# Layer-one epilogue of the mobility GNN pipelined in two half-chunks, with node scaling shared by ScalarE and VectorE and the layer norm applied on VectorE

A Trainium2 kernel in raw Bass, reviewed for correctness before it was run.

## The reference

~~~python
import numpy as np
import jax
import jax.numpy as jnp
def _softmax(x, axis=-1):
    return jax.nn.softmax(x, axis=axis)
def _gelu(x):
    return jax.nn.gelu(x, approximate=True)
def _silu(x):
    return jax.nn.silu(x)
def _sigmoid(x):
    return jax.nn.sigmoid(x)
def _layernorm(x, axis=-1, eps=1e-05):
    m = jnp.mean(x, axis=axis, keepdims=True)
    v = jnp.var(x, axis=axis, keepdims=True)
    return (x - m) / jnp.sqrt(v + eps)
def _scatter_add(tgt, idx, src, axis=0):
    return tgt.at[idx].add(src)
def _segment_sum(src, seg, n):
    return jax.ops.segment_sum(src, seg, n)
kernel_name = 'mk_adj_resnorm_d2_adj_r2_8b7bb7'
def setup_inputs(seed: int=0):
    np.random.seed(seed)
    _w = jnp.asarray
    def _rec_inputs():
        import jax
        import jax.numpy as jnp
        _gk = jax.random.key(seed)
        x = -0.0005207 + 1.001 * jax.random.normal(jax.random.fold_in(_gk, 1), (4096, 128), jnp.float32)
        _w = (1.0 + jnp.arange(4096, dtype=jnp.float32)) ** (-0.5)
        _w = _w / _w.mean()
        _pij = jnp.clip(0.00195312 * _w[:, None] * _w[None, :], 0.0, 1.0)
        _a = jax.random.uniform(jax.random.fold_in(_gk, 2), (4096, 4096)) < _pij
        _a = jnp.logical_or(_a, jnp.eye(4096, dtype=bool))
        _af = _a.astype(jnp.float32)
        _af = _af * jax.random.uniform(jax.random.fold_in(_gk, 3), (4096, 4096), jnp.float32, 0.05, 1)
        adj = _af
        return (x, adj)
    x, adj = _rec_inputs()
    def _L0_gnn_setup():
        import jax, jax.numpy as jnp
        import numpy as np
        N = 4096
        D = 128
        L = 3
        def _cxin_conv(x, a, eps, W, b):
            ax = a @ x
            h = ax + (1.0 + eps[0]) * ax
            for i in range(L):
                h = jax.nn.relu(h @ W[i].T + b[i])
            return h
        key = jax.random.key(seed)
        ks = jax.random.split(key, 8)
        s = 1.0 / np.sqrt(D)
        return {'x1': jax.random.normal(ks[0], (N, D), jnp.float32), 'x2': jax.random.normal(ks[1], (N, D), jnp.float32), 'G1': jax.random.uniform(ks[2], (N, N), jnp.float32), 'G2': jax.random.uniform(ks[3], (N, N), jnp.float32), 'eps1': jnp.zeros((1,), jnp.float32), 'eps2': jnp.zeros((1,), jnp.float32), 'W1': jax.random.normal(ks[4], (L, D, D), jnp.float32) * s, 'b1': jnp.zeros((L, D), jnp.float32), 'W2': jax.random.normal(ks[5], (L, D, D), jnp.float32) * s, 'b2': jnp.zeros((L, D), jnp.float32), 'Wm': jax.random.normal(ks[6], (D, 2 * D), jnp.float32) * (1.0 / np.sqrt(2 * D)), 'bm': jnp.zeros((D,), jnp.float32)}
    _L0_gnn_all = _L0_gnn_setup()
    _L0_gnn_in = {k: v for k, v in _L0_gnn_all.items() if k in ('x2', 'eps1', 'eps2', 'W1', 'b1', 'W2', 'b2', 'Wm', 'bm')}
    del _L0_gnn_all
    def _L1_gnn_setup():
        import jax, jax.numpy as jnp
        import numpy as np
        THRESH = 1e-06
        EPS = 1e-08
        LN_EPS = 1e-05
        def _layer(h, M, W_in, b_in, W_out, b_out, W_self, b_self, gamma, beta):
            A = M / (jnp.sum(M, axis=0, keepdims=True) + EPS)
            mask = A > THRESH
            W = jnp.where(mask, A, 0.0)
            T = h @ W_in + b_in
            weighted_sum = jnp.einsum('ji,jd->id', W, T)
            weight_sum = jnp.sum(W, axis=0)
            has_edge = jnp.any(mask, axis=0)
            agg = jnp.where(has_edge[:, None], weighted_sum / (weight_sum[:, None] + EPS), T)
            agg = agg @ W_out + b_out
            out = agg + (h @ W_self + b_self)
            mu = jnp.mean(out, axis=-1, keepdims=True)
            var = jnp.mean(jnp.square(out - mu), axis=-1, keepdims=True)
            out = (out - mu) * jax.lax.rsqrt(var + LN_EPS) * gamma + beta
            return out
        key = jax.random.key(seed)
        ks = jax.random.split(key, 16)
        N, D_IN, D_H, D_OUT = (4096, 128, 256, 128)
        s = 0.05
        return {'node_features': jax.random.normal(ks[0], (N, D_IN), jnp.float32), 'mobility_matrix': jax.random.uniform(ks[1], (N, N), jnp.float32), 'W_in1': jax.random.normal(ks[2], (D_IN, D_H)) * s, 'b_in1': jnp.zeros((D_H,)), 'W_out1': jax.random.normal(ks[3], (D_H, D_H)) * s, 'b_out1': jnp.zeros((D_H,)), 'W_self1': jax.random.normal(ks[4], (D_IN, D_H)) * s, 'b_self1': jnp.zeros((D_H,)), 'g1': jnp.ones((D_H,)), 'be1': jnp.zeros((D_H,)), 'W_in2': jax.random.normal(ks[5], (D_H, D_OUT)) * s, 'b_in2': jnp.zeros((D_OUT,)), 'W_out2': jax.random.normal(ks[6], (D_OUT, D_OUT)) * s, 'b_out2': jnp.zeros((D_OUT,)), 'W_self2': jax.random.normal(ks[7], (D_H, D_OUT)) * s, 'b_self2': jnp.zeros((D_OUT,)), 'g2': jnp.ones((D_OUT,)), 'be2': jnp.zeros((D_OUT,))}
    _L1_gnn_all = _L1_gnn_setup()
    _L1_gnn_in = {k: v for k, v in _L1_gnn_all.items() if k in ('W_in1', 'b_in1', 'W_out1', 'b_out1', 'W_self1', 'b_self1', 'g1', 'be1', 'W_in2', 'b_in2', 'W_out2', 'b_out2', 'W_self2', 'b_self2', 'g2', 'be2')}
    del _L1_gnn_all
    return {'x': x, 'adj': adj, 'L0_gnn_x2': _L0_gnn_in['x2'], 'L0_gnn_eps1': _L0_gnn_in['eps1'], 'L0_gnn_eps2': _L0_gnn_in['eps2'], 'L0_gnn_W1': _L0_gnn_in['W1'], 'L0_gnn_b1': _L0_gnn_in['b1'], 'L0_gnn_W2': _L0_gnn_in['W2'], 'L0_gnn_b2': _L0_gnn_in['b2'], 'L0_gnn_Wm': _L0_gnn_in['Wm'], 'L0_gnn_bm': _L0_gnn_in['bm'], 'L1_gnn_W_in1': _L1_gnn_in['W_in1'], 'L1_gnn_b_in1': _L1_gnn_in['b_in1'], 'L1_gnn_W_out1': _L1_gnn_in['W_out1'], 'L1_gnn_b_out1': _L1_gnn_in['b_out1'], 'L1_gnn_W_self1': _L1_gnn_in['W_self1'], 'L1_gnn_b_self1': _L1_gnn_in['b_self1'], 'L1_gnn_g1': _L1_gnn_in['g1'], 'L1_gnn_be1': _L1_gnn_in['be1'], 'L1_gnn_W_in2': _L1_gnn_in['W_in2'], 'L1_gnn_b_in2': _L1_gnn_in['b_in2'], 'L1_gnn_W_out2': _L1_gnn_in['W_out2'], 'L1_gnn_b_out2': _L1_gnn_in['b_out2'], 'L1_gnn_W_self2': _L1_gnn_in['W_self2'], 'L1_gnn_b_self2': _L1_gnn_in['b_self2'], 'L1_gnn_g2': _L1_gnn_in['g2'], 'L1_gnn_be2': _L1_gnn_in['be2']}
def reference(x, adj, L0_gnn_x2, L0_gnn_eps1, L0_gnn_eps2, L0_gnn_W1, L0_gnn_b1, L0_gnn_W2, L0_gnn_b2, L0_gnn_Wm, L0_gnn_bm, L1_gnn_W_in1, L1_gnn_b_in1, L1_gnn_W_out1, L1_gnn_b_out1, L1_gnn_W_self1, L1_gnn_b_self1, L1_gnn_g1, L1_gnn_be1, L1_gnn_W_in2, L1_gnn_b_in2, L1_gnn_W_out2, L1_gnn_b_out2, L1_gnn_W_self2, L1_gnn_b_self2, L1_gnn_g2, L1_gnn_be2):
    import jax
    import jax.numpy as jnp
    def _L0_gnn_ref(x1, x2, G1, G2, eps1, eps2, W1, b1, W2, b2, Wm, bm):
        import jax, jax.numpy as jnp
        import numpy as np
        N = 4096
        D = 128
        L = 3
        def _cxin_conv(x, a, eps, W, b):
            ax = a @ x
            h = ax + (1.0 + eps[0]) * ax
            for i in range(L):
                h = jax.nn.relu(h @ W[i].T + b[i])
            return h
        out1 = _cxin_conv(x1, G1, eps1, W1, b1)
        out2 = _cxin_conv(x2, G2, eps2, W2, b2)
        merged = jnp.concatenate((out1, out2), axis=1)
        return merged @ Wm.T + bm
    def _L1_gnn_ref(node_features, mobility_matrix, W_in1, b_in1, W_out1, b_out1, W_self1, b_self1, g1, be1, W_in2, b_in2, W_out2, b_out2, W_self2, b_self2, g2, be2):
        import jax, jax.numpy as jnp
        import numpy as np
        THRESH = 1e-06
        EPS = 1e-08
        LN_EPS = 1e-05
        def _layer(h, M, W_in, b_in, W_out, b_out, W_self, b_self, gamma, beta):
            A = M / (jnp.sum(M, axis=0, keepdims=True) + EPS)
            mask = A > THRESH
            W = jnp.where(mask, A, 0.0)
            T = h @ W_in + b_in
            weighted_sum = jnp.einsum('ji,jd->id', W, T)
            weight_sum = jnp.sum(W, axis=0)
            has_edge = jnp.any(mask, axis=0)
            agg = jnp.where(has_edge[:, None], weighted_sum / (weight_sum[:, None] + EPS), T)
            agg = agg @ W_out + b_out
            out = agg + (h @ W_self + b_self)
            mu = jnp.mean(out, axis=-1, keepdims=True)
            var = jnp.mean(jnp.square(out - mu), axis=-1, keepdims=True)
            out = (out - mu) * jax.lax.rsqrt(var + LN_EPS) * gamma + beta
            return out
        h = _layer(node_features, mobility_matrix, W_in1, b_in1, W_out1, b_out1, W_self1, b_self1, g1, be1)
        h = jax.nn.relu(h)
        h = _layer(h, mobility_matrix, W_in2, b_in2, W_out2, b_out2, W_self2, b_self2, g2, be2)
        h = jax.nn.relu(h)
        return h
    x = _layernorm(x + _L0_gnn_ref(x, L0_gnn_x2, adj, adj, L0_gnn_eps1, L0_gnn_eps2, L0_gnn_W1, L0_gnn_b1, L0_gnn_W2, L0_gnn_b2, L0_gnn_Wm, L0_gnn_bm), axis=-1)
    x = _layernorm(x + _L1_gnn_ref(x, adj, L1_gnn_W_in1, L1_gnn_b_in1, L1_gnn_W_out1, L1_gnn_b_out1, L1_gnn_W_self1, L1_gnn_b_self1, L1_gnn_g1, L1_gnn_be1, L1_gnn_W_in2, L1_gnn_b_in2, L1_gnn_W_out2, L1_gnn_b_out2, L1_gnn_W_self2, L1_gnn_b_self2, L1_gnn_g2, L1_gnn_be2), axis=-1)
    return x
_drawn_inputs = setup_inputs
def setup_inputs(seed=0):
    import zlib
    import numpy as np
    out = dict(_drawn_inputs(seed))
    spreads = {'L0_gnn_b1': (0.0, 0.1),
     'L0_gnn_b2': (0.0, 0.1),
     'L0_gnn_bm': (0.0, 0.1),
     'L1_gnn_b_in1': (0.0, 0.1),
     'L1_gnn_b_out1': (0.0, 0.1),
     'L1_gnn_b_self1': (0.0, 0.1),
     'L1_gnn_g1': (1.0, 0.2),
     'L1_gnn_be1': (0.0, 0.1),
     'L1_gnn_b_in2': (0.0, 0.1),
     'L1_gnn_b_out2': (0.0, 0.1),
     'L1_gnn_b_self2': (0.0, 0.1),
     'L1_gnn_g2': (1.0, 0.2),
     'L1_gnn_be2': (0.0, 0.1)}
    factors = {}
    for name, (base, spread) in spreads.items():
        noise = np.random.default_rng([zlib.crc32(name.encode()), seed]).standard_normal(out[name].shape)
        drawn = base * np.exp(spread * noise) if base else spread * noise
        out[name] = jnp.asarray(drawn.astype(out[name].dtype))
    for name, factor in factors.items():
        out[name] = (out[name] * factor).astype(out[name].dtype)
    return out
~~~

## The kernel before

This version passed the check below.

Parts that the change does not touch are left out, as marked.

~~~python
import numpy as np
import concourse.bass as bass
from concourse import mybir
from contextlib import ExitStack
N = 4096
D = 128
DH = 256
LAYERS = 3
TN = N // D
CH = 512
NCH = N // CH
TPC = CH // D
KT = 2
G = TN // KT
XT = 2 * TN // 8
TILES = NCH * G
LOAD = KT * CH
NRAW = 8
NSPLIT = 4
LOOK = 2
THRESH = 1e-06
EPS = 1e-08
LN_EPS = 1e-05
SMALL = 2 * THRESH * N
SUM_LIMIT = 1.5 * N
def gnn_kernel(nc, adj_rows, adj_cols, x_in, x2_in, mlp_w, merge_w, win1_t, wout1, wself1,
               win2_t, wout2, wself2, cols_in, rows_in, eps_in, ident_in, r_dram, out):
    f32, f32r, i32 = mybir.dt.float32, mybir.dt.float32r, mybir.dt.int32
    ALU, ACT, AX = mybir.AluOpType, mybir.ActivationFunctionType, mybir.AxisListType
    ds = bass.ds
    ctx = ExitStack()
    with ctx:
        def sb(name, shape, dt=f32):
            return ctx.enter_context(nc.sbuf_tensor(name, shape, dt))
        def sem(name):
            return ctx.enter_context(nc.semaphore(name))
# ... lines 37 to 102 left out
        big = ctx.enter_context(nc.psum_tensor("big", [128, 4 * CH], f32))
        sm = ctx.enter_context(nc.psum_tensor("sm", [128, 4, CH], f32))
# ... lines 105 to 127 left out
        h_hi_done = sem("h_hi_done")
        h_lo_done = sem("h_lo_done")
        totals = sem("totals")
        flag_ps = sem("flag_ps")
        flag_v = sem("flag_v")
        r_rows_sb = sem("r_rows_sb")
        r_stored = sem("r_stored")
        rb_in = sem("rb_in")
        wsum_in = sem("wsum_in")
        wsum_ps = sem("wsum_ps")
        node_v = sem("node_v")
        u_ps = sem("u_ps")
        u_scaled = sem("u_scaled")
        u_sb = sem("u_sb")
        ut_ps = sem("ut_ps")
        ut_sb = sem("ut_sb")
        hn_sb = sem("hn_sb")
        o1_ps = sem("o1_ps")
        var1 = sem("var1")
        std1 = sem("std1")
        rstd1 = sem("rstd1")
        rstd2 = sem("rstd2")
        z2_sb = sem("z2_sb")
        y2_ps = sem("y2_ps")
        z_sb = sem("z_sb")
        z_ps = sem("z_ps")
        h2_sb = sem("h2_sb")
        g2_ps = sem("g2_ps")
        g2_sb = sem("g2_sb")
        t_lo_done = sem("t_lo_done")
        t_ps = sem("t_ps")
        node_steps = sem("node_steps")
        own_steps = sem("own_steps")
# ... lines 161 to 164 left out
        out_done = sem("out_done")
        class Chain:
            def __init__(self, eng, s, per_chunk, c):
                self.eng, self.sem, self.k, self.c, self.n = eng, s, per_chunk, c, 0
            def step(self, ins):
                self.n += 1
                ins.then_inc(self.sem, 1)
            def wait(self):
                wait_ge(self.eng, self.sem, self.c * self.k + self.n)
        def wait_ge(eng, s, value):
            assert not isinstance(value, int) or value > 0
            eng.wait_ge(s, value)
        V0, V1, V2 = 5, 4, 8
        def tile(p, c, g):
            return c * G + (p * TILES + g)
        def at(p, c, g):
            if p == 0 and isinstance(c, int):
                return tile(p, c, g) + 2 * (g // 4 + 1)
            return tile(p, c, g) + XT
        def aggregated(eng, p, c):
            wait_ge(eng, used, c * G + (p * TILES + G))
        def slot_of(p, c, g):
            return (at(p, c, g) if p == 0 and isinstance(c, int) else g) % NRAW
        def uses(p, c, g):
            return at(p, c, g) // NRAW + 1 if isinstance(c, int) \
                else c * (G // NRAW) + ((XT + p * TILES + g) // NRAW + 1)
        FEATURES = [(part, b, 6 * part + b) for part in range(XT // 2) for b in range(2)]
# ... lines 192 to 237 left out
        def _(act):
            for dst, src in ((mlp[:, :, :], mlp_w), (merge[:, :, :], merge_w), (w_self1[:, :], wself1),
# ... lines 240 to 243 left out
                             (axA[:, 0:DH], win1_t), (m1A, wout1), (y0[:, 0:D], wout2)):
                act.dma_start(dst, src).then_inc(w_in, 16)
            def split_features(g):
                for part, b, n in FEATURES:
                    if 4 * part == g:
                        act.wait_ge(raw_in[n % NRAW], 16 * (n // NRAW + 1))
                        nc.scalar.activation(xs_hi[:, b, part * LOAD:(part + 1) * LOAD], raw[:, n % NRAW, :],
                                             ACT.Copy).then_inc(hi_done, 1)
            def copy_products():
                act.wait_ge(setup, 1)
                act.wait_ge(prod_ps, 1)
                nc.scalar.copy(w_c1[:, :], sm[:, 0, 0:DH])
                nc.scalar.copy(bc1_row[:, :], sm[:, 1, 0:DH])
                nc.scalar.copy(w_2[:, :, 0, :], sm[:, 2, 0:2 * D].rearrange("p (a n) -> p a n", a=2))
                nc.scalar.copy(out2_rows[:, 0:D], sm[:, 3, 0:D]).then_inc(prod_sb, 1)
            def split(p, c, g):
                if p == 0 and isinstance(c, int):
                    split_features(g)
                wait_ge(act, raw_in[slot_of(p, c, g)], 16 * uses(p, c, g))
                if p:
                    wait_ge(act, masked, c * G + ((p - 1) * TILES + g + 1))
                if not (p == 0 and isinstance(c, int) and g < NSPLIT):
                    wait_ge(act, used, tile(p, c, g) - NSPLIT + 1)
                dst = hi[:, g % NSPLIT, :]
                src = raw[:, slot_of(p, c, g), :]
                if p:
                    nc.scalar.activation(dst, src, ACT.Copy).then_inc(hi_done, 1)
                    return
                for k in range(KT):
                    last = nc.scalar.activation(dst[:, k * CH:(k + 1) * CH], src[:, k * CH:(k + 1) * CH], ACT.Copy,
                                                accum_out=s_part[:, ds(c + (g * KT + k) * NCH, 1)])
                last.then_inc(hi_done, 1)
            def normalise(dst, y, width):
                for t in range(TPC):
                    cols = slice(t * width, (t + 1) * width)
                    last = nc.scalar.activation(dst[:, cols], y[:, cols], ACT.Identity, scale=rstd[:, t:t + 1],
                                                bias=shift[:, t:t + 1])
                return last
            def scale_nodes(c):
                for t in range(TPC):
                    last = nc.scalar.activation(u_n[:, t * D:(t + 1) * D], sm[:, 0, t * D:(t + 1) * D], ACT.Copy,
                                                scale=qe[:, ds(c * TPC + t, 1)])
                last.then_inc(u_scaled, 1)
            def finish0(g, c):
                if g == 2:
                    aggregated(act, 0, c)
                    bank = (c % 2) * CH
                    nc.scalar.activation(axA, big[:, ds(bank, CH)], ACT.Copy, scale=scale[:, 0:1])
                    nc.scalar.activation(axB, big[:, ds(bank + 2 * CH, CH)], ACT.Copy,
                                         scale=scale[:, 1:2]).then_inc(agg_out, 1)
                if g in (4, 6, 8):
                    layer = (g - 4) // 2
                    wait_ge(act, mlp_ps, c * LAYERS + layer + 1)
                    dst = ((m1A, m1B), (axA, axB))[layer % 2]
                    for b in range(2):
                        last = nc.scalar.activation(dst[b], sm[:, b, :], ACT.Relu,
                                                    bias=bias_cols[:, b * LAYERS + layer:b * LAYERS + layer + 1])
                    last.then_inc(mlp_sb, 1)
                if g == 12:
                    wait_ge(act, var0, c + 1)
                    nc.scalar.activation(std[:, :], mv[:, :, 1], ACT.Sqrt, bias=ln_eps[:, :]).then_inc(std0, 1)
                if g == 13:
                    wait_ge(act, h_nat, c + 1)
                    nc.scalar.activation(h_hi[:, ds(c * CH, CH)], y0, ACT.Copy).then_inc(h_hi_done, 1)
            def finish1(g, c):
                if g == 3:
                    aggregated(act, 1, c)
                    nc.scalar.activation(ut, big[:, ds((c % 2) * CH, CH)], ACT.Copy).then_inc(agg_out, 1)
                if g == 5:
                    wait_ge(act, u_ps, c + 1)
                    wait_ge(act, node_v, c + 1)
                    scale_nodes(c)
                    nc.scalar.activation(h_t, sm[:, 2, :], ACT.Copy)
                if g == 7:
                    wait_ge(act, ut_ps, c + 1)
                    nc.scalar.activation(u_t, sm[:, 1, :], ACT.Copy).then_inc(ut_sb, 1)
                if g == 12:
                    wait_ge(act, var1, c + 1)
                    nc.scalar.activation(std[:, :], mv[:, :, 1], ACT.Sqrt, bias=ln_eps[:, :]).then_inc(std1, 1)
                if g == 13:
                    wait_ge(act, rstd1, c + 1)
                    flat = y1.rearrange("p t n -> p (t n)")
                    normalise(flat, flat, DH).then_inc(z_sb, 1)
                if g == 14:
                    wait_ge(act, z_ps, c + 1)
                    for b in range(2):
                        last = nc.scalar.activation(h2t[:, b, :], sm[:, b, :], ACT.Relu,
                                                    scale=bias_cols[:, 6 + b:7 + b], bias=bias_cols[:, 8 + b:9 + b])
                    last.then_inc(h2_sb, 1)
                if g == 15:
                    wait_ge(act, g2_ps, c + 1)
                    g2 = sm[:, 2:4, :].rearrange("p a (b m n) -> p (a b) m n", b=2, m=2)
                    nc.scalar.activation(t_hi[:, ds(c * CH, CH)].rearrange("p (t n) -> p t n", n=D),
                                         g2[:, :, 0, :], ACT.Copy)
                    nc.scalar.activation(own_hi[:, ds(c * CH, CH)].rearrange("p (t n) -> p t n", n=D),
                                         g2[:, :, 1, :], ACT.Copy).then_inc(g2_sb, 1)
            def finish2(g, c):
                if g == 3:
                    aggregated(act, 2, c)
                    nc.scalar.activation(ut, big[:, ds((c % 2) * CH, CH)], ACT.Copy).then_inc(agg_out, 1)
                if g == 5:
                    wait_ge(act, t_ps, c + 1)
                    scale_nodes(c)
                if g in (8, 12):
                    k = (g - 8) // 4
                    wait_ge(act, var2, c * 2 + k + 1)
                    nc.scalar.activation(std[:, :], mv[:, :, 1], ACT.Sqrt, bias=ln_eps[:, :]).then_inc(std2, 1)
                if g == 9:
                    wait_ge(act, rstd2, c + 1)
                    normalise(z2, u_n, D).then_inc(z2_sb, 1)
                if g == 13:
                    wait_ge(act, out_sb, c + 1)
                    act.dma_start(out[ds(c, 1)].rearrange("a p n -> p (a n)"), z3).then_inc(out_done, 16)
            finish = (finish0, finish1, finish2)
            for p in range(3):
                def chunk(c, p=p):
                    first = isinstance(c, int)
                    for g in range(G):
# ... lines 362 to 366 left out
                        elif not first:
                            finish[p](g, c - 1)
                sweep(act, chunk)
            for g in range(G):
                finish2(g, NCH - 1)
        @block.vector
        def _(dve):
# ... lines 374 to 393 left out
            def split_features(g):
                for part, b, n in FEATURES:
                    if 4 * part == g:
                        cols = slice(part * LOAD, (part + 1) * LOAD)
                        dve.wait_ge(hi_done, n + 1)
                        nc.vector.tensor_tensor(xs_lo[:, b, cols], raw[:, n % NRAW, :], xs_hi[:, b, cols].bitcast(f32),
                                                ALU.subtract).then_inc(lo_done, 1)
            def split(p, c, g):
                first = p == 0 and isinstance(c, int)
# ... lines 403 to 416 left out
            def mask(p, c, g, flag):
                n = c * G + ((p - 1) * TILES + g)
                src = raw[:, g % NRAW, :]
                with dve.If(flag == 1):
                    before = n * 3 if p == 1 else n + 2 * TILES
                    half = (c % 2) * CH
                    wait_ge(dve, rb_in, (c + ((p - 1) * NCH + 1)) * 16)
                    wait_ge(dve, raw_in[g % NRAW], 16 * uses(p, c, g))
                    for k in range(KT):
                        part = src[:, k * CH:(k + 1) * CH]
                        last = nc.vector.tensor_tensor(part, part, rb[:, ds(half, CH)], ALU.mult)
                    last.then_inc(gen, 1)
                    wait_ge(dve, gen, before + 1)
                    made = nc.vector.scalar_tensor_tensor(src, src, THRESH, src, ALU.is_gt, ALU.mult)
                    if p == 2:
                        made.then_inc(masked, 1)
                    else:
                        made.then_inc(gen, 1)
                        wait_ge(dve, gen, before + 2)
                        acc = w_acc[:, ds(half, CH)]
                        parts = [src[:, k * CH:(k + 1) * CH] for k in range(KT)]
                        if g == 0:
                            if not (isinstance(c, int) and c < 2):
                                wait_ge(dve, wsum_in, c - 1)
                            nc.vector.tensor_copy(acc, parts[0]).then_inc(gen, 1)
                        else:
                            wait_ge(dve, masked, n)
                            nc.vector.tensor_tensor(acc, acc, parts[0], ALU.add).then_inc(gen, 1)
                        wait_ge(dve, gen, before + 3)
                        nc.vector.tensor_tensor(acc, acc, parts[1], ALU.add).then_inc(masked, 1)
                with dve.Else():
                    dve.sem_inc(masked, 1)
            def layer_norm_stats(chain, y, width, ready):
                chain.wait()
                for t in range(TPC):
                    last = nc.vector.bn_stats(stats[:, t, :], y[:, t * width:(t + 1) * width])
                chain.step(last)
                chain.wait()
                dve.sem_inc(passed, 1)
                for t in range(TPC):
                    last = nc.vector.bn_aggr(mv[:, t, :], stats[:, t, :])
                last.then_inc(ready, 1)
            def normalise(chain, dst, y, width):
                chain.step(nc.vector.reciprocal(rstd[:, :], std[:, :]))
                chain.wait()
                for t in range(TPC):
                    cols = slice(t * width, (t + 1) * width)
                    last = nc.vector.tensor_scalar(dst[:, cols], y[:, cols], mv[:, t, 0:1], rstd[:, t:t + 1],
                                                   ALU.subtract, ALU.mult)
                return last
            chains = {}
            def factor_and_shift(chain):
                chain.step(nc.vector.reciprocal(rstd[:, :], std[:, :]))
                chain.wait()
                return nc.vector.scalar_tensor_tensor(shift[:, :], mv[:, :, 0], -1.0, rstd[:, :], ALU.mult, ALU.mult)
            def row4(row):
                return row.rearrange("p (a n) -> p a n", a=1).broadcast_to([128, TPC, row.shape[-1]])
            def t4(x):
                return x.rearrange("p (t n) -> p t n", t=TPC)
            def finish0(g, c):
                if g == 6:
                    k = chains[0] = Chain(dve, v0, V0, c)
                    k.step(nc.vector.tensor_tensor(res0, xs_hi[:, 0, ds(c * CH, CH)].bitcast(f32),
                                                   xs_lo[:, 0, ds(c * CH, CH)].bitcast(f32), ALU.add))
                    k.wait()
                    k.step(nc.vector.tensor_tensor(t4(res0), t4(res0), row4(bm_row), ALU.add))
                k = chains.get(0)
                if g == 10:
                    wait_ge(dve, merged, c + 1)
                    k.wait()
                    k.step(nc.vector.tensor_tensor(y0, sm[:, 2, :], res0, ALU.add))
                if g == 11:
                    layer_norm_stats(k, y0, D, var0)
                if g == 12:
                    wait_ge(dve, std0, c + 1)
                    normalise(k, y0, y0, D).then_inc(h_nat, 1)
                    assert k.n == V0, k.n
                if g == 14:
                    wait_ge(dve, h_hi_done, c + 1)
                    nc.vector.tensor_tensor(h_lo[:, ds(c * CH, CH)], y0, h_hi[:, ds(c * CH, CH)].bitcast(f32),
                                            ALU.subtract).then_inc(h_lo_done, 1)
            def node_factors(wsum, r, nodes, steps, before):
                rec, has, q, width = nd[:, 1], nd[:, 2], nd[:, 3], wsum.shape[-1]
                rec, has, q = (x[:, 0:width] for x in (rec, has, q))
                nc.vector.tensor_scalar(rec, wsum, EPS, None, ALU.add).then_inc(steps, 1)
                wait_ge(dve, steps, before + 1)
                nc.vector.tensor_scalar(has, wsum, 0.0, None, ALU.is_gt)
                nc.vector.reciprocal(rec, rec).then_inc(steps, 1)
                wait_ge(dve, steps, before + 2)
                nc.vector.tensor_tensor(q, rec, r, ALU.mult)
                nc.vector.tensor_tensor(rec, wsum, rec, ALU.mult)
                nc.vector.tensor_scalar(ne[:, nodes], has, -1.0, 1.0, ALU.mult, ALU.add).then_inc(steps, 1)
                wait_ge(dve, steps, before + 3)
                nc.vector.tensor_tensor(qe[:, nodes], q, has, ALU.mult)
                nc.vector.tensor_tensor(beta[:, nodes], rec, ne[:, nodes], ALU.add).then_inc(steps, 1)
                wait_ge(dve, steps, before + 4)
            def finish1(g, c, flag):
                if g == 0:
                    chains[0] = Chain(dve, v1, V1, c)
                    with dve.If(flag == 1):
                        wait_ge(dve, masked, (c + 1) * G)
                        nc.vector.tensor_copy(wk_sum, w_acc[:, ds((c % 2) * CH, CH)]).then_inc(wsum_in, 1)
                    with dve.Else():
                        dve.sem_inc(wsum_in, 1)
                    nc.vector.tensor_tensor(h_n, h_hi[:, ds(c * CH, CH)].bitcast(f32),
                                            h_lo[:, ds(c * CH, CH)].bitcast(f32), ALU.add).then_inc(hn_sb, 1)
                k = chains.get(0)
                if g == 3:
                    with dve.If(flag == 1):
                        wait_ge(dve, wsum_ps, c + 1)
                        nc.vector.tensor_copy(nd[:, 0, 0:TPC], sm[:, 3, 0:TPC]).then_inc(node_steps, 1)
                        wait_ge(dve, node_steps, c * 5 + 5)
                        node_factors(nd[:, 0, 0:TPC], ones[:, 0:TPC], ds(c * TPC, TPC), node_steps, c * 5 + 5)
                        nc.vector.tensor_copy(nd[:, 0, 0:1], ones[:, 0:1]).then_inc(node_v, 1)
                    with dve.Else():
                        dve.sem_inc(node_v, 1)
                if g == 6:
                    with dve.If(flag == 1):
                        wait_ge(dve, u_scaled, c + 1)
                        for t in range(TPC):
                            cols = slice(t * D, (t + 1) * D)
                            last = nc.vector.scalar_tensor_tensor(u_n[:, cols], h_n[:, cols], ne[:, ds(c * TPC + t, 1)],
                                                                  u_n[:, cols], ALU.mult, ALU.add)
                        last.then_inc(u_sb, 1)
                    with dve.Else():
                        dve.sem_inc(u_sb, 1)
                if g in (9, 10):
                    half = g - 9
                    wait_ge(dve, o1_ps, c * 2 + half + 1)
                    for t in range(2 * half, 2 * half + 2):
                        last = nc.vector.scalar_tensor_tensor(y1[:, t, :], bc1_row[:, :], beta[:, ds(c * TPC + t, 1)],
                                                              pair[:, t, :], ALU.mult, ALU.add)
                    k.step(last)
                if g == 11:
                    layer_norm_stats(k, y1.rearrange("p t n -> p (t n)"), DH, var1)
                if g == 12:
                    wait_ge(dve, std1, c + 1)
                    factor_and_shift(k).then_inc(rstd1, 1)
                    assert k.n == V1, k.n
                if g == 15:
                    wait_ge(dve, g2_sb, c + 1)
                    g2 = sm[:, 2:4, :].rearrange("p a (b m n) -> p (a b) m n", b=2, m=2)
                    for m, (up, low) in enumerate(((t_hi, t_lo), (own_hi, own_lo))):
                        last = nc.vector.tensor_tensor(t4(low[:, ds(c * CH, CH)]), g2[:, :, m, :],
                                                       t4(up[:, ds(c * CH, CH)].bitcast(f32)), ALU.subtract)
                    last.then_inc(t_lo_done, 1)
            def finish2(g, c, flag):
                if g == 6:
                    k = chains[0] = Chain(dve, v2, V2, c)
                    with dve.If(flag == 1):
                        wait_ge(dve, u_scaled, c + (NCH + 1))
                        for n, part in enumerate((t_hi, t_lo)):
                            for t in range(TPC):
                                cols = slice(t * D, (t + 1) * D)
                                last = nc.vector.scalar_tensor_tensor(
                                    u_n[:, cols], part[:, ds(c * CH + t * D, D)].bitcast(f32),
                                    ne[:, ds(c * TPC + t, 1)], u_n[:, cols], ALU.mult, ALU.add)
                            last.then_inc(own_steps, 1)
                            wait_ge(dve, own_steps, c * 2 + n + 1)
                        nc.vector.tensor_copy(nd[:, 0, 0:1], ones[:, 0:1])
                    with dve.Else():
                        dve.sem_inc(passed, 1)
                    wait_ge(dve, u_scaled, c + (NCH + 1))
                    wait_ge(dve, y2_ps, c + 1)
                    k.step(nc.vector.tensor_tensor(u_n, sm[:, 1, :], u_n, ALU.add))
                k = chains.get(0)
                if g == 7:
                    layer_norm_stats(k, u_n, D, var2)
                if g == 8:
                    wait_ge(dve, std2, c * 2 + 1)
                    factor_and_shift(k).then_inc(rstd2, 1)
                if g == 10:
                    wait_ge(dve, z2_sb, c + 1)
                    k.step(nc.vector.tensor_tensor(t4(z2), t4(z2), row4(g2_row), ALU.mult))
                    k.wait()
                    k.step(nc.vector.tensor_tensor(t4(z2), t4(z2), row4(be2_row), ALU.add))
# ... lines 593 to 596 left out
                if g == 12:
                    wait_ge(dve, std2, c * 2 + 2)
                    wait_ge(dve, out_done, c * 16 + 16)
                    normalise(k, z3, z2, D).then_inc(out_sb, 1)
                    assert k.n == V2, k.n
            def lay_out_biases():
                dve.wait_ge(prod_sb, 1)
                for n, (dst, row) in enumerate(((add1, b_out1), (add2, out2_rows))):
                    high, low = wk[:, 4, 0:DH], wk[:, 4, DH:2 * DH]
                    nc.vector.tensor_copy(dst[:, :], row).then_inc(biases, 1)
                    dve.wait_ge(biases, 4 * n + 2)
                    nc.vector.tensor_tensor(low, row, dst[:, :].bitcast(f32), ALU.subtract).then_inc(biases, 1)
                    dve.wait_ge(biases, 4 * n + 3)
                    nc.vector.tensor_scalar(low, low, part0[:, 1:2], None, ALU.mult).then_inc(biases, 1)
                    dve.wait_ge(biases, 4 * n + 4)
                    nc.vector.scalar_tensor_tensor(dst[:, :], dst[:, :].bitcast(f32), part0[:, 0:1], low,
                                                   ALU.mult, ALU.add).then_inc(biases, 1)
                dve.wait_ge(biases, 9)
            def chunk0(c):
# ... lines 616 to 630 left out
            nc.vector.tensor_scalar(over[:, TN:2 * TN], s_all[:, :], 0.0, None, ALU.is_le)
            nc.vector.tensor_scalar(r_all[:, :], s_all[:, :], EPS, None, ALU.add).then_inc(totals, 1)
            dve.wait_ge(totals, 2)
            nc.vector.reciprocal(r_all[:, :], r_all[:, :])
# ... lines 635 to 641 left out
            dve.wait_ge(r_rows_sb, 1)
            nc.vector.tensor_tensor(ws_fast[:, :], s_all[:, :], r_all[:, :], ALU.mult).then_inc(flag_v, 1)
            dve.wait_ge(flag_v, 1)
            node_factors(ws_fast[:, :], r_all[:, :], slice(0, TN), node_steps, 0)
# ... lines 646 to 670 left out
        def _(pe):
            def weight_products():
                pe.wait_ge(w_in, 16 * 12)
                pe.wait_ge(setup, 1)
                w_in1t = axA[:, 0:DH].rearrange("p (a n) -> p a n", a=2)
                w_out1 = m1A.rearrange("p (a n) -> p a n", a=2)
# ... lines 677 to 681 left out
                for a in range(2):
                    nc.tensor.matmul(sm[:, 2, a * D:(a + 1) * D], w_in2t[:, a, :], w_out2, start=True, stop=True)
                nc.tensor.matmul(sm[:, 3, 0:D], col_rep[:, 2, :], w_out2, start=True, stop=True).then_inc(prod_ps, 1)
            def aggregate(p, c, g):
                feats = [(xs_hi[:, 0, :], xs_lo[:, 0, :]), (xs_hi[:, 1, :], xs_lo[:, 1, :])] if p == 0 \
                    else [(h_hi[:, :], h_lo[:, :])] if p == 1 else [(t_hi, t_lo)]
                if p == 0 and isinstance(c, int) and g % 4 == 0:
                    pe.wait_ge(lo_done, at(p, c, g))
                ts = [g * KT + k for k in range(KT)]
                if p and isinstance(c, int) and ts[0] in (0, TPC * (NCH - 1)):
                    pe.wait_ge(h_lo_done if p == 1 else t_lo_done, NCH if g else NCH - 1)
                slot = g % NSPLIT
                wait_ge(pe, hi_done, at(p, c, g) + 1)
                last = None
                def product(f, weights, moving, t, k, first, final):
# ... lines 697 to 699 left out
                for k, t in enumerate(ts):
                    for f, (w_hi, w_lo) in enumerate(feats):
                        product(f, w_hi, hi, t, k, g == 0 and k == 0, False)
                        product(f, w_lo, hi, t, k, False, False)
                wait_ge(pe, lo_done, at(p, c, g) + 1)
                for k, t in enumerate(ts):
                    for f, (w_hi, w_lo) in enumerate(feats):
                        last = product(f, w_hi, lo, t, k, False, g == G - 1 and k == KT - 1)
                last.then_inc(used, 1)
            def finish0(g, c):
                if g in (1, 3, 5):
                    layer = (g - 1) // 2
                    if layer == 0:
                        wait_ge(pe, agg_out, c + 1)
                    else:
                        wait_ge(pe, mlp_sb, c * LAYERS + layer)
                    src = ((axA, axB), (m1A, m1B))[layer % 2]
                    for b in range(2):
                        last = nc.tensor.matmul(sm[:, b, :], mlp[:, b * LAYERS + layer, :], src[b],
                                                start=True, stop=True)
                    last.then_inc(mlp_ps, 1)
                if g == 7:
                    wait_ge(pe, mlp_sb, c * LAYERS + LAYERS)
                    for t in range(TPC):
                        for b, src in enumerate((m1A, m1B)):
                            last = nc.tensor.matmul(sm[:, 2, t * D:(t + 1) * D], src[:, t * D:(t + 1) * D],
                                                    merge[:, b, :], start=b == 0, stop=b == 1)
                    last.then_inc(merged, 1)
            def finish1(g, c, flag):
                if g == 0:
                    wait_ge(pe, wsum_in, c + 1)
                    with pe.If(flag == 1):
                        for t in range(TPC):
                            last = nc.tensor.matmul(sm[:, 3, t:t + 1], wk_sum[:, t * D:(t + 1) * D], ones[:, 0:1],
                                                    start=True, stop=True)
                        last.then_inc(wsum_ps, 1)
                    with pe.Else():
                        pe.sem_inc(wsum_ps, 1)
                if g == 1:
                    wait_ge(pe, hn_sb, c + 1)
                    for t in range(TPC):
                        nc.tensor.transpose(sm[:, 2, t * D:(t + 1) * D], h_n[:, t * D:(t + 1) * D], ident[:, :])
                    wait_ge(pe, agg_out, c + NCH + 1)
                    for t in range(TPC):
                        last = nc.tensor.transpose(sm[:, 0, t * D:(t + 1) * D], ut[:, t * D:(t + 1) * D], ident[:, :])
                    last.then_inc(u_ps, 1)
                if g == 3:
                    wait_ge(pe, u_scaled, c + 1)
                    wait_ge(pe, u_sb, c + 1)
                    for t in range(TPC):
                        last = nc.tensor.transpose(sm[:, 1, t * D:(t + 1) * D], u_n[:, t * D:(t + 1) * D], ident[:, :])
                    last.then_inc(ut_ps, 1)
                if g in (5, 6):
                    half = g - 5
                    wait_ge(pe, ut_sb, c + 1)
                    for t in range(2 * half, 2 * half + 2):
                        nc.tensor.matmul(pair[:, t, :], rows01[:, :], add1[:, :], start=True, stop=False)
                        nc.tensor.matmul(pair[:, t, :], u_t[:, t * D:(t + 1) * D], w_c1[:, :], start=False, stop=False)
                        last = nc.tensor.matmul(pair[:, t, :], h_t[:, t * D:(t + 1) * D], w_self1[:, :],
                                                start=False, stop=True)
                    last.then_inc(o1_ps, 1)
                if g == 10:
                    wait_ge(pe, z_sb, c + 1)
                    for b in range(2):
                        for t in range(TPC):
                            last = nc.tensor.transpose(sm[:, b, t * D:(t + 1) * D], y1[:, t, b * D:(b + 1) * D],
                                                       ident[:, :])
                    last.then_inc(z_ps, 1)
                if g in (11, 12):
                    half = g - 11
                    wait_ge(pe, h2_sb, c + 1)
                    for t in range(2 * half, 2 * half + 2):
                        dst = sm[:, 2 + half, (t % 2) * DH:(t % 2 + 1) * DH]
                        nc.tensor.matmul(dst, rows01[:, :], add2[:, :], start=True, stop=False)
                        for b in range(2):
                            last = nc.tensor.matmul(dst, h2t[:, b, t * D:(t + 1) * D],
                                                    w_2[:, b, :, :].rearrange("p a n -> p (a n)"),
                                                    start=False, stop=b == 1)
                    if half:
                        last.then_inc(g2_ps, 1)
            def finish2(g, c):
                if g == 1:
                    wait_ge(pe, agg_out, c + 2 * NCH + 1)
                    for t in range(TPC):
                        last = nc.tensor.transpose(sm[:, 0, t * D:(t + 1) * D], ut[:, t * D:(t + 1) * D], ident[:, :])
                    last.then_inc(t_ps, 1)
                if g == 2:
                    wait_ge(pe, t_lo_done, c + 1)
                    for bank, parts in ((1, (own_hi, own_lo)), (2, (h_hi, h_lo))):
                        for n, part in enumerate(parts):
                            last = nc.tensor.matmul(sm[:, bank, :], ident_r[:, :], part[:, ds(c * CH, CH)],
                                                    start=n == 0, stop=n == 1)
                    last.then_inc(y2_ps, 1)
            flag = None
            for p in range(3):
                def chunk(c, p=p):
# ... lines 796 to 812 left out
                if p == 0:
                    pe.wait_ge(totals, 4)
                    nc.tensor.matmul(sm[:, 3, 0:1], ones[:, :], bad[:, 0:1], start=True, stop=True)
                    nc.tensor.transpose(sm[0:TN, 3, 128:256], r_all[:, :], ident[:, :]).then_inc(flag_ps, 1)
                    pe.wait_ge(flag_v, 1)
                    flag = pe.value_load(flag_i[0:1, 0:1], min_val=0, max_val=1)
            for g in range(G):
                finish2(g, NCH - 1)
def kernel(**inputs):
# ... lines 822 to 851 left out
    args = {k: nc.dram_tensor(k, v.shape, f32, kind="ExternalInput").ap() for k, v in arrays.items()}
    args["r_dram"] = nc.dram_tensor("r_dram", (TN, 128), f32).ap()
    args["out"] = nc.dram_tensor("out", (NCH, 128, CH), f32, kind="ExternalOutput").ap()
# ... lines 855 to 859 left out
~~~

## The change

The change shortens the dependent chain that finishes each 512-node chunk of the first mobility layer while the next chunk is aggregated. Layer-norm statistics, square root, normalisation, transposes, ReLU and second-layer products now run in two halves of two node tiles, and each half has its own semaphore count. VectorE takes two of the four node scalings and the whole normalisation, which removes the `rstd1` handshake. The copy of the transposed features into `h_t` moves forward and waits for its own semaphore, `ht_ps`.

~~~diff
--- before.py
+++ after.py
@@ -136,17 +136,18 @@
         wsum_in = sem("wsum_in")
         wsum_ps = sem("wsum_ps")
         node_v = sem("node_v")
         u_ps = sem("u_ps")
+        u_scaled_v = sem("u_scaled_v")
+        ht_ps = sem("ht_ps")
         u_scaled = sem("u_scaled")
         u_sb = sem("u_sb")
         ut_ps = sem("ut_ps")
         ut_sb = sem("ut_sb")
         hn_sb = sem("hn_sb")
         o1_ps = sem("o1_ps")
         var1 = sem("var1")
         std1 = sem("std1")
-        rstd1 = sem("rstd1")
         rstd2 = sem("rstd2")
         z2_sb = sem("z2_sb")
         y2_ps = sem("y2_ps")
         z_sb = sem("z_sb")
@@ -173,9 +174,13 @@
                 wait_ge(self.eng, self.sem, self.c * self.k + self.n)
         def wait_ge(eng, s, value):
             assert not isinstance(value, int) or value > 0
             eng.wait_ge(s, value)
-        V0, V1, V2 = 5, 4, 8
+        A_STD, A_H2, A_G2 = (10, 11), (13, 14), (15, 16)
+        V_Y1, V_NORM, V_LO = (8, 9), (11, 12), (15, 16)
+        P_OUT, P_Z, P_G2 = (5, 6), (9, 10), (11, 13)
+        A_G2, V_LO = (15, 15), (15, 15)
+        V0, V1, V2 = 5, 6, 8
         def tile(p, c, g):
             return c * G + (p * TILES + g)
         def at(p, c, g):
             if p == 0 and isinstance(c, int):
@@ -278,10 +283,10 @@
                     cols = slice(t * width, (t + 1) * width)
                     last = nc.scalar.activation(dst[:, cols], y[:, cols], ACT.Identity, scale=rstd[:, t:t + 1],
                                                 bias=shift[:, t:t + 1])
                 return last
-            def scale_nodes(c):
-                for t in range(TPC):
+            def scale_nodes(c, tiles=TPC):
+                for t in range(tiles):
                     last = nc.scalar.activation(u_n[:, t * D:(t + 1) * D], sm[:, 0, t * D:(t + 1) * D], ACT.Copy,
                                                 scale=qe[:, ds(c * TPC + t, 1)])
                 last.then_inc(u_scaled, 1)
             def finish0(g, c):
@@ -308,36 +313,38 @@
             def finish1(g, c):
                 if g == 3:
                     aggregated(act, 1, c)
                     nc.scalar.activation(ut, big[:, ds((c % 2) * CH, CH)], ACT.Copy).then_inc(agg_out, 1)
+                if g == 4:
+                    wait_ge(act, ht_ps, c + 1)
+                    nc.scalar.activation(h_t, sm[:, 2, :], ACT.Copy)
                 if g == 5:
                     wait_ge(act, u_ps, c + 1)
                     wait_ge(act, node_v, c + 1)
-                    scale_nodes(c)
-                    nc.scalar.activation(h_t, sm[:, 2, :], ACT.Copy)
+                    scale_nodes(c, 2)
                 if g == 7:
                     wait_ge(act, ut_ps, c + 1)
                     nc.scalar.activation(u_t, sm[:, 1, :], ACT.Copy).then_inc(ut_sb, 1)
-                if g == 12:
-                    wait_ge(act, var1, c + 1)
-                    nc.scalar.activation(std[:, :], mv[:, :, 1], ACT.Sqrt, bias=ln_eps[:, :]).then_inc(std1, 1)
-                if g == 13:
-                    wait_ge(act, rstd1, c + 1)
-                    flat = y1.rearrange("p t n -> p (t n)")
-                    normalise(flat, flat, DH).then_inc(z_sb, 1)
-                if g == 14:
-                    wait_ge(act, z_ps, c + 1)
+                if g in A_STD:
+                    half = A_STD.index(g)
+                    wait_ge(act, var1, c * 2 + half + 1)
+                    nc.scalar.activation(std[:, 2 * half:2 * half + 2], mv[:, 2 * half:2 * half + 2, 1], ACT.Sqrt,
+                                         bias=ln_eps[:, :]).then_inc(std1, 1)
+                if g in A_H2:
+                    half = A_H2.index(g)
+                    wait_ge(act, z_ps, c * 2 + half + 1)
+                    cols = slice(half * DH, (half + 1) * DH)
                     for b in range(2):
-                        last = nc.scalar.activation(h2t[:, b, :], sm[:, b, :], ACT.Relu,
+                        last = nc.scalar.activation(h2t[:, b, cols], sm[:, half, b * DH:(b + 1) * DH], ACT.Relu,
                                                     scale=bias_cols[:, 6 + b:7 + b], bias=bias_cols[:, 8 + b:9 + b])
                     last.then_inc(h2_sb, 1)
-                if g == 15:
-                    wait_ge(act, g2_ps, c + 1)
-                    g2 = sm[:, 2:4, :].rearrange("p a (b m n) -> p (a b) m n", b=2, m=2)
-                    nc.scalar.activation(t_hi[:, ds(c * CH, CH)].rearrange("p (t n) -> p t n", n=D),
-                                         g2[:, :, 0, :], ACT.Copy)
-                    nc.scalar.activation(own_hi[:, ds(c * CH, CH)].rearrange("p (t n) -> p t n", n=D),
-                                         g2[:, :, 1, :], ACT.Copy).then_inc(g2_sb, 1)
+                for half in (h for h in range(2) if A_G2[h] == g):
+                    wait_ge(act, g2_ps, c * 2 + half + 1)
+                    g2 = sm[:, 2 + half, :].rearrange("p (b m n) -> p b m n", b=2, m=2)
+                    for m, dst in enumerate((t_hi, own_hi)):
+                        last = nc.scalar.activation(dst[:, ds(c * CH + half * DH, DH)].rearrange("p (t n) -> p t n", n=D),
+                                                    g2[:, :, m, :], ACT.Copy)
+                    last.then_inc(g2_sb, 1)
             def finish2(g, c):
                 if g == 3:
                     aggregated(act, 2, c)
                     nc.scalar.activation(ut, big[:, ds((c % 2) * CH, CH)], ACT.Copy).then_inc(agg_out, 1)
@@ -445,22 +452,22 @@
                         wait_ge(dve, gen, before + 3)
                         nc.vector.tensor_tensor(acc, acc, parts[1], ALU.add).then_inc(masked, 1)
                 with dve.Else():
                     dve.sem_inc(masked, 1)
-            def layer_norm_stats(chain, y, width, ready):
+            def layer_norm_stats(chain, y, width, ready, tiles=range(TPC)):
                 chain.wait()
-                for t in range(TPC):
+                for t in tiles:
                     last = nc.vector.bn_stats(stats[:, t, :], y[:, t * width:(t + 1) * width])
                 chain.step(last)
                 chain.wait()
                 dve.sem_inc(passed, 1)
-                for t in range(TPC):
+                for t in tiles:
                     last = nc.vector.bn_aggr(mv[:, t, :], stats[:, t, :])
                 last.then_inc(ready, 1)
-            def normalise(chain, dst, y, width):
-                chain.step(nc.vector.reciprocal(rstd[:, :], std[:, :]))
+            def normalise(chain, dst, y, width, tiles=slice(0, TPC)):
+                chain.step(nc.vector.reciprocal(rstd[:, tiles], std[:, tiles]))
                 chain.wait()
-                for t in range(TPC):
+                for t in range(tiles.start, tiles.stop):
                     cols = slice(t * width, (t + 1) * width)
                     last = nc.vector.tensor_scalar(dst[:, cols], y[:, cols], mv[:, t, 0:1], rstd[:, t:t + 1],
                                                    ALU.subtract, ALU.mult)
                 return last
@@ -529,37 +536,49 @@
                         node_factors(nd[:, 0, 0:TPC], ones[:, 0:TPC], ds(c * TPC, TPC), node_steps, c * 5 + 5)
                         nc.vector.tensor_copy(nd[:, 0, 0:1], ones[:, 0:1]).then_inc(node_v, 1)
                     with dve.Else():
                         dve.sem_inc(node_v, 1)
+                if g == 5:
+                    wait_ge(dve, u_ps, c + 1)
+                    wait_ge(dve, u_scaled, c + 1)
+                    for t in range(2, TPC):
+                        last = nc.vector.tensor_scalar(u_n[:, t * D:(t + 1) * D], sm[:, 0, t * D:(t + 1) * D],
+                                                       qe[:, ds(c * TPC + t, 1)], None, ALU.mult)
+                    last.then_inc(u_scaled_v, 1)
                 if g == 6:
                     with dve.If(flag == 1):
-                        wait_ge(dve, u_scaled, c + 1)
+                        wait_ge(dve, u_scaled_v, c + 1)
                         for t in range(TPC):
                             cols = slice(t * D, (t + 1) * D)
                             last = nc.vector.scalar_tensor_tensor(u_n[:, cols], h_n[:, cols], ne[:, ds(c * TPC + t, 1)],
                                                                   u_n[:, cols], ALU.mult, ALU.add)
                         last.then_inc(u_sb, 1)
                     with dve.Else():
                         dve.sem_inc(u_sb, 1)
-                if g in (9, 10):
-                    half = g - 9
+                if g in V_Y1:
+                    half = V_Y1.index(g)
                     wait_ge(dve, o1_ps, c * 2 + half + 1)
-                    for t in range(2 * half, 2 * half + 2):
+                    tiles = range(2 * half, 2 * half + 2)
+                    for t in tiles:
                         last = nc.vector.scalar_tensor_tensor(y1[:, t, :], bc1_row[:, :], beta[:, ds(c * TPC + t, 1)],
                                                               pair[:, t, :], ALU.mult, ALU.add)
                     k.step(last)
-                if g == 11:
-                    layer_norm_stats(k, y1.rearrange("p t n -> p (t n)"), DH, var1)
-                if g == 12:
-                    wait_ge(dve, std1, c + 1)
-                    factor_and_shift(k).then_inc(rstd1, 1)
+                    layer_norm_stats(k, y1.rearrange("p t n -> p (t n)"), DH, var1, tiles)
+                if g in V_NORM:
+                    half = V_NORM.index(g)
+                    wait_ge(dve, std1, c * 2 + half + 1)
+                    flat = y1.rearrange("p t n -> p (t n)")
+                    normalise(k, flat, flat, DH, slice(2 * half, 2 * half + 2)).then_inc(z_sb, 1)
+                if g == 15:
                     assert k.n == V1, k.n
-                if g == 15:
-                    wait_ge(dve, g2_sb, c + 1)
-                    g2 = sm[:, 2:4, :].rearrange("p a (b m n) -> p (a b) m n", b=2, m=2)
-                    for m, (up, low) in enumerate(((t_hi, t_lo), (own_hi, own_lo))):
-                        last = nc.vector.tensor_tensor(t4(low[:, ds(c * CH, CH)]), g2[:, :, m, :],
-                                                       t4(up[:, ds(c * CH, CH)].bitcast(f32)), ALU.subtract)
+                    for half in range(2):
+                        wait_ge(dve, g2_sb, c * 2 + half + 1)
+                        g2 = sm[:, 2 + half, :].rearrange("p (b m n) -> p b m n", b=2, m=2)
+                        for m, (up, low) in enumerate(((t_hi, t_lo), (own_hi, own_lo))):
+                            cols = ds(c * CH + half * DH, DH)
+                            last = nc.vector.tensor_tensor(low[:, cols].rearrange("p (t n) -> p t n", n=D), g2[:, :, m, :],
+                                                           up[:, cols].bitcast(f32).rearrange("p (t n) -> p t n", n=D),
+                                                           ALU.subtract)
                     last.then_inc(t_lo_done, 1)
             def finish2(g, c, flag):
                 if g == 6:
                     k = chains[0] = Chain(dve, v2, V2, c)
@@ -737,47 +756,49 @@
                         pe.sem_inc(wsum_ps, 1)
                 if g == 1:
                     wait_ge(pe, hn_sb, c + 1)
                     for t in range(TPC):
-                        nc.tensor.transpose(sm[:, 2, t * D:(t + 1) * D], h_n[:, t * D:(t + 1) * D], ident[:, :])
+                        last = nc.tensor.transpose(sm[:, 2, t * D:(t + 1) * D], h_n[:, t * D:(t + 1) * D], ident[:, :])
+                    last.then_inc(ht_ps, 1)
                     wait_ge(pe, agg_out, c + NCH + 1)
                     for t in range(TPC):
                         last = nc.tensor.transpose(sm[:, 0, t * D:(t + 1) * D], ut[:, t * D:(t + 1) * D], ident[:, :])
                     last.then_inc(u_ps, 1)
                 if g == 3:
                     wait_ge(pe, u_scaled, c + 1)
+                    wait_ge(pe, u_scaled_v, c + 1)
                     wait_ge(pe, u_sb, c + 1)
                     for t in range(TPC):
                         last = nc.tensor.transpose(sm[:, 1, t * D:(t + 1) * D], u_n[:, t * D:(t + 1) * D], ident[:, :])
                     last.then_inc(ut_ps, 1)
-                if g in (5, 6):
-                    half = g - 5
+                if g in P_OUT:
+                    half = P_OUT.index(g)
                     wait_ge(pe, ut_sb, c + 1)
                     for t in range(2 * half, 2 * half + 2):
                         nc.tensor.matmul(pair[:, t, :], rows01[:, :], add1[:, :], start=True, stop=False)
                         nc.tensor.matmul(pair[:, t, :], u_t[:, t * D:(t + 1) * D], w_c1[:, :], start=False, stop=False)
                         last = nc.tensor.matmul(pair[:, t, :], h_t[:, t * D:(t + 1) * D], w_self1[:, :],
                                                 start=False, stop=True)
                     last.then_inc(o1_ps, 1)
-                if g == 10:
-                    wait_ge(pe, z_sb, c + 1)
+                if g in P_Z:
+                    half = P_Z.index(g)
+                    wait_ge(pe, z_sb, c * 2 + half + 1)
                     for b in range(2):
-                        for t in range(TPC):
-                            last = nc.tensor.transpose(sm[:, b, t * D:(t + 1) * D], y1[:, t, b * D:(b + 1) * D],
-                                                       ident[:, :])
+                        for t in range(2):
+                            last = nc.tensor.transpose(sm[:, half, b * DH + t * D:b * DH + (t + 1) * D],
+                                                       y1[:, 2 * half + t, b * D:(b + 1) * D], ident[:, :])
                     last.then_inc(z_ps, 1)
-                if g in (11, 12):
-                    half = g - 11
-                    wait_ge(pe, h2_sb, c + 1)
+                if g in P_G2:
+                    half = P_G2.index(g)
+                    wait_ge(pe, h2_sb, c * 2 + half + 1)
                     for t in range(2 * half, 2 * half + 2):
                         dst = sm[:, 2 + half, (t % 2) * DH:(t % 2 + 1) * DH]
                         nc.tensor.matmul(dst, rows01[:, :], add2[:, :], start=True, stop=False)
                         for b in range(2):
                             last = nc.tensor.matmul(dst, h2t[:, b, t * D:(t + 1) * D],
                                                     w_2[:, b, :, :].rearrange("p a n -> p (a n)"),
                                                     start=False, stop=b == 1)
-                    if half:
-                        last.then_inc(g2_ps, 1)
+                    last.then_inc(g2_ps, 1)
             def finish2(g, c):
                 if g == 1:
                     wait_ge(pe, agg_out, c + 2 * NCH + 1)
                     for t in range(TPC):
~~~

## The check

The check is the build for the chip, then a run in the instruction-level simulator with its race detector on. The run must end, and the outputs must be finite and agree with the reference within bounds. The ways it can end:

A. it passes
B. a data race: two accesses to the same memory (SBUF, PSUM or DRAM) that nothing orders, a PSUM bank conflict among them
C. a semaphore race: a wait that different increments can meet, or an increment or clear that is not ordered with a wait and can change what the wait sees
D. deadlock or hang: instructions wait on each other for ever, whether the build finds the cycle, the simulator stops, or the run times out
E. NaN or inf turns up in an output or on the way
F. wrong values: finite, but they differ from the reference by more than the check allows
G. a read of memory that was never written or still holds another tile's data, or an access out of bounds
H. the build refuses the kernel: no space, an operand or instruction that the hardware rules do not allow, or a check of the builder such as low-precision accumulation
I. the chip stops the program with an error

## The review, before the run

**`u_n` and `sm` bank 0.** PE fills bank 0 and raises `u_ps`. ScalarE scales tiles 0 and 1 through `scale_nodes(c, 2)`. VectorE waits `u_ps` and `u_scaled` before it reads tiles 2 and 3, so the two engines never share the bank. PE's transposes wait `u_scaled`, `u_scaled_v` and `u_sb`. The explicit `u_scaled_v` wait is needed because the `Else` branch raises `u_sb` with a bare `sem_inc`. In the flagged branch, VectorE waits `u_scaled_v` before reading its own writes. `u_scaled` still rises once per chunk, so `c + (NCH+1)` in `finish2` holds.

**`h_t` and bank 2.** `ht_ps` sits on the last `h_n` transpose, and ScalarE reads bank 2 after it while PE may write bank 0. PE reads `h_t` after `ut_sb`, which a later ScalarE instruction raises. For the next chunk, `ht_ps` follows the old matmuls in PE order.

**Chain count.** Each half steps once for `y1` and once for `bn_stats`, at 8 and 9. Each normalise steps once, at 11 and 12. That is six, equal to `V1`, and asserted at 15.

**Semaphore counts.** `var1`, `std1`, `z_sb`, `z_ps`, `h2_sb`, `g2_ps` and `g2_sb` each rise twice per chunk from a single engine. Every wait is `c * 2 + half + 1`. `t_lo_done` is outside the half loop and rises once, as `finish2` and `aggregate` expect.

**`mv`, `std`, `rstd`.** The halves use columns 0–1 and 2–3, which are disjoint. VectorE's reads of `mv` are ordered through `var1` → ScalarE → `std1`. Reciprocal to use is covered by `chain.wait()`. Overwrites in the next chunk come after later chain waits.

**`y1`, `h2t` and the banks.**
- Half 0 is transposed into bank 0 and half 1 into bank 1; ScalarE reads bank 0 while PE writes bank 1.
- PE reads `y1` tiles 0–1 while VectorE rewrites tiles 2–3.
- `h2t` columns 0–255 and 256–511 are written and read by half.
- Products go to bank `2 + half`. VectorE reads bank 2 only after ScalarE's first `g2_sb`, while ScalarE reads bank 3.
- In the next chunk `hn_sb` comes after VectorE's last read, so PE may overwrite bank 2. On the flagged path `wsum_in` protects bank 3.

**Layout.** Tile `2*half+t` lands at `half*DH + t*D`, the offset the product reads. The `(b m n)` view of one bank is 2×2×128 and matches the two-tile destination.

**Deadlock.**
- ScalarE's split of group g needs PE's aggregate g−4.
- PE 5 waits for ScalarE 7, which waits for PE 3, which waits for VectorE 6.
- VectorE 8 and 9 wait for PE 5 and 6. ScalarE 10 and 11 follow them, then VectorE 11 and 12.
- PE 9 and 10 wait for VectorE 11 and 12, whose splits need at most aggregate 8.
- ScalarE 13 and 14 follow PE 9 and 10; PE 11 and 13 follow them; ScalarE 15 and VectorE 15 close the chain.
- In pass 2, chunk 0, `aggregate` at group 14 waits for the eighth `t_lo_done`. PE's last product is at 13, before it, so there is no cycle.
- `A_G2` is first set to (15, 16), and 16 would never run. The reassignment to (15, 15) makes both halves run at 15.

**Numerics.** `(y − mean)·rstd` replaces scale and shift with the same fp32 quantities, as `finish0` already does.

**Least trust.** The work buffers `ut`, `h_t`, `y1` and `h2t` may be views of one allocation that is not shown. The old order would have tolerated `h_t` over `ut`, or `h2t` over `y1`. The new order would not: `h_t` is written before `u_ps`, and `h2t` half 0 before `y1` half 1 is transposed. Nothing shown indicates such an overlap. In-place normalisation and distinct names suggest separate slots.

Chances: A 79%, B 11%, C 1%, D 4%, E 1%, F 2%, G 1%, H 1%, I 0%.

Forecast: A

## The result

The version passed the check.

## Which parts matter

Each of these was run through the same check:

- the change without its part at lines 752 to 779 (from `if g in (5, 6):`) of the kernel before: failed with a data race ("RaceCondition: Single-core race (core 0) / WRITE(wk) without proper synchronization with prior op READ(wk) which is PE instruction #1846, but this WRITE is only synchronized with PE instructions through #1831. / Prior Instruction I-6151 :  PE Matmult out=[dt.float32@sm_set+256:[[2048, 128], [1, 128]]] in=[dt.float32@ident_set:[[128, 128], [1, 128]], dt.float32@wk_set+3072:[[4096, 128], [1, 128]]] start_tensor_calc=True stop_tensor_calc=True is_transpose=True tile_size=(128, 128) tile_position=(0, 0) ")

## Why

The run passed, and one run with a part left out shows one ordering that the change depends on.

**`y1` in halves.** VectorE normalises in place, `normalise(k, flat, flat, DH, slice(2 * half, 2 * half + 2)).then_inc(z_sb, 1)`. PE transposes two tiles after `wait_ge(pe, z_sb, c * 2 + half + 1)`. While PE reads tiles 0 and 1, VectorE may rewrite tiles 2 and 3, and the two never meet.

The run that kept the earlier PE part failed here. Its wait was `wait_ge(pe, z_sb, c + 1)`, followed by transposes of all four tiles. On chunk 0 the value is 1, which the first half alone supplies.

The reported read goes to `sm_set+256`. In the old loop, b=0 and t=2 gives that column, and the source is `y1[:, 2, 0:D]`, a second-half tile. The prior access is a PE read of `wk` at 3072. The tool names the later access only as WRITE(wk). That it is VectorE's second normalisation, and that `y1` starts at 2560 inside `wk`, are inferences from these offsets.

The same left-out run also raises `z_ps` once per chunk, against ScalarE's `wait_ge(act, z_ps, c * 2 + half + 1)`. A stall would follow by reading, but the race was reported first.

**Bank 0 between ScalarE and VectorE.** ScalarE scales tiles 0 and 1 from `sm` bank 0, VectorE tiles 2 and 3. VectorE first takes `wait_ge(dve, u_scaled, c + 1)`, so it enters the bank after ScalarE has left it. With only the `u_ps` wait, both engines could read one bank at once (not run).

**`u_n` into the transposes.** In the branch with flag 0, `dve.sem_inc(u_sb, 1)` is not attached to VectorE's scaling. The new `wait_ge(pe, u_scaled_v, c + 1)` covers tiles 2 and 3 there. In the other branch, VectorE waits for `u_scaled_v` before it updates `u_n`.

**`h_t` moved forward.** ScalarE copies bank 2 after `ht_ps`, which sits on the last `h_n` transpose. PE uses `h_t` after `ut_sb`, raised by a later ScalarE instruction. The next `ht_ps` follows PE's old reads of `h_t` in PE order.

**Banks 2 and 3.** Product halves go to bank `2 + half`. VectorE reads a bank after that half's `g2_sb`, which ScalarE raises when it has finished with it. Within the first mobility layer, PE's next write to bank 2 follows `hn_sb`, raised after VectorE's last read; after that layer's last chunk, PE first waits for the eighth `t_lo_done`.

**Counts and progress.** The chain takes two steps per half for `y1` and `bn_stats` and one per half for the normalisation, which gives `V1` = 6 and is asserted. `A_G2` is first (15, 16) and then (15, 15). With 16 kept, the second half would never run, since g stops at 15, and VectorE's wait for the second `g2_sb` would not be met (not run).

PE's aggregate at group 14 of pass 2, chunk 0, wants the eighth `t_lo_done`. VectorE raises it at step 15. By the split waits that step needs aggregate 11 and PE's product at 13, both earlier in PE order.

**Not settled.** The printed result does not say which value of `flag` the run took, so one branch of each `If` may be unexercised. The views of `wk` are not fully visible. The pass shows no harmful overlap on this run, but does not show the slots themselves.

## On a chip

The pass says nothing about whether the half-chunk schedule is faster. ScalarE's `ACT.Sqrt`, which still feeds the normalisation, should also be measured on a chip: the Trainium skill, "ScalarE: Activation LUTs", gives sqrt a loose error budget and advises checking it. The first point rests on nothing shown, the second on that page and the code.

## The review in hindsight

The forecast was right. The deciding step was "PE reads `y1` tiles 0–1 while VectorE rewrites tiles 2–3", together with "Every wait is `c * 2 + half + 1`". The left-out run shows exactly that pair breaking when PE goes back to one wait per chunk and reads all four tiles.

The least-trust place, overlapping views of one allocation, was well chosen. The race message confirms that a `wk` tensor holds a buffer PE transposes, and the pass shows no harmful overlap.

One step was thin: "Overwrites in the next chunk come after later chain waits". ScalarE never takes a chain wait. What orders its next write of `std` after VectorE's `reciprocal` is the next `var1` (after the layer's last chunk, `var2`), which VectorE raises later in its own order. The conclusion stands, but the semaphore that carries it should have been named.

## What to carry to other kernels

When a handshake is split into halves, change the producer's increments, the consumer's counts and the consumer's range of tiles together. A consumer left at the old count and the old range can be released by the first half and read tiles whose rewrite nothing orders with the read, as in the left-out run. In-place updates deserve this check first. For each half, write down the tiles written, the tiles read and the count that joins them.
